# A change to a kernel

A Trainium2 kernel in raw Bass for eight cores. Each change is traced through the code before it is run; then its result is given, and at the end why.

## The inputs

The reference program's inputs, by name, type and shape, before any split over the cores:

~~~text
L0_attn_hidden_states: float32 [2, 4096, 2048]
L0_attn_Wq: float32 [2048, 2048]
L0_attn_Wk: float32 [2048, 512]
L0_attn_Wv: float32 [2048, 512]
L0_attn_Wo: float32 [2048, 2048]
L0_ffn_gate_w: int32 [8192, 2048]
L0_ffn_gate_scale: float32 [8192]
L0_ffn_up_w: int32 [8192, 2048]
L0_ffn_up_scale: float32 [8192]
L0_ffn_down_w: int32 [2048, 8192]
L0_ffn_down_scale: float32 [2048]
~~~

## The kernel

This version passes the check below.

~~~python
import contextlib
import numpy as np
import ml_dtypes
import concourse.bass as bass
import concourse.mybir as mybir
from concourse.bass_utils import run_bass_kernel_spmd
F32 = mybir.dt.float32
BF16 = mybir.dt.bfloat16
I32 = mybir.dt.int32
AF = mybir.ActivationFunctionType
ALU = mybir.AluOpType
AX = mybir.AxisListType
B, S, D = 2, 4096, 2048
HQ, HKV, HD = 16, 4, 128
NCORES = 8
T = 1024
HALO = 512
TK = T + HALO
KC = D // 128
IC = 8192 // 128
NQT = T // 128
EPS = 1e-5
BIG = 1.0e30
HALF = 32
FIN = 12
NIT = HQ * NQT
NPR = 8
LAG = 13
SB0 = 16512
KB = 1024
def build_nc():
    nc = bass.Bass("TRN2", target_bir_lowering=False)
    x_own = nc.dram_tensor("x_own", [KC, 128, T], F32, kind="ExternalInput")
    x_halo = nc.dram_tensor("x_halo", [128, KC * HALO], F32, kind="ExternalInput")
    x_res = nc.dram_tensor("x_res", [NQT, 128, D], F32, kind="ExternalInput")
    masks = nc.dram_tensor("masks", [128, 5 * 640], BF16, kind="ExternalInput")
    wq_os = nc.dram_tensor("wq_os", [HQ, 128, 2048], F32, kind="ExternalInput")
    wk_os = nc.dram_tensor("wk_os", [HKV, 128, 2048], F32, kind="ExternalInput")
    wv_ks = nc.dram_tensor("wv_ks", [KC, 128, 512], F32, kind="ExternalInput")
    wo_bs = nc.dram_tensor("wo_bs", [4, 128, HQ * 512], F32, kind="ExternalInput")
    wg_is = nc.dram_tensor("wg_is", [IC, 128, 2048], I32, kind="ExternalInput")
    wu_is = nc.dram_tensor("wu_is", [IC, 128, 2048], I32, kind="ExternalInput")
    wd_bs = nc.dram_tensor("wd_bs", [4, 16, 128, 2048], I32, kind="ExternalInput")
    gu_scl = nc.dram_tensor("gu_scl", [128, 128], F32, kind="ExternalInput")
    d_scl = nc.dram_tensor("d_scl", [128, D], F32, kind="ExternalInput")
    ident = nc.dram_tensor("ident", [128, 128], BF16, kind="ExternalInput")
    y_out = nc.dram_tensor("y", [NQT, 128, D], F32, kind="ExternalOutput")
    def at(name, cols, dt, off):
        return nc.alloc_sbuf_tensor_at(name, [128, cols], dt, offset=SB0 + off)
    xo = at("xo", KC * T, BF16, 0)
    xh = at("xh", KC * HALO, BF16, 32 * KB)
    wv = at("wv", KC * 512, BF16, 48 * KB)
    wk = at("wk", HKV * 2048, BF16, 64 * KB)
    vT = at("vT", 12 * 512, BF16, 80 * KB)
    kT = at("kT", HKV * TK, BF16, 92 * KB)
    qT = [at(f"qT{i}", 4 * T, BF16, (104 + 8 * i) * KB) for i in range(2)]
    wq_off = [120 + 4 * i for i in range(4)] + [176 + 4 * i for i in range(4)] + [64 + 4 * i for i in range(4)]
    wq = [at(f"wq{i}", 2048, BF16, wq_off[i] * KB) for i in range(12)]
    msk = at("msk", 5 * 640, BF16, 136 * KB)
    prb_off = [136 * KB + 6400 + 1280 * i for i in range(6)] + [192 * KB + 512 + 5120 + 1280 * i for i in range(2)]
    prb = [at(f"prb{i}", 640, BF16, prb_off[i]) for i in range(NPR)]
    pT_off = [150 * KB, 155 * KB, 192 * KB + 512]
    pT = [at(f"pT{i}", 5 * 512, BF16, pT_off[i]) for i in range(3)]
    attn = at("attn", HQ * T, BF16, 160 * KB)
    wo = [at(f"wo{i}", HQ * 512, BF16, (32 + 16 * i) * KB) for i in range(2)]
    s_off = [0, 8, 16, 24, 64, 72, 120, 128]
    Sx = [at(f"Sx{i}", D, F32, s_off[i] * KB) for i in range(NQT)]
    y1T = at("y1T", KC * T, BF16, 80 * KB)
    y1b = [at(f"y1b{i}", D, BF16, (112 + 4 * i) * KB) for i in range(2)]
    wgu = [at(f"wgu{i}", 2048, BF16, (136 + 4 * i) * KB) for i in range(5)]
    wd = [at("wd0", 2048, BF16, 112 * KB), at("wd1", 2048, BF16, 116 * KB),
          at("wd2", 2048, BF16, 156 * KB)]
    h_lo = at("h_lo", 16 * T, BF16, 160 * KB)
    h_hi = at("h_hi", 16 * T, BF16, 32 * KB)
    wdf_off = [80 + 4 * i for i in range(8)] + [136 + 4 * i for i in range(4)]
    wdf = [at(f"wdf{i}", 2048, BF16, wdf_off[i] * KB) for i in range(FIN)]
    o = 192 * KB
    gus = at("gus", 128, F32, o)
    dsc = at("dsc", D, F32, o + 512)
    idn = at("idn", 128, BF16, o + 8704)
    mins = [at(f"mins{i}", 1, F32, o + 8960 + 32 * i) for i in range(8)]
    sums = [at(f"sums{i}", 1, F32, o + 9216 + 32 * i) for i in range(8)]
    rec = [at(f"rec{i}", 1, F32, o + 9472 + 32 * i) for i in range(8)]
    bst = [at(f"bst{i}", 24, F32, o + 10112 + 96 * i) for i in range(8)]
    mv = [at(f"mv{i}", 2, F32, o + 10880 + 32 * i) for i in range(8)]
    sd = [at(f"sd{i}", 1, F32, o + 11136 + 32 * i) for i in range(8)]
    rs = [at(f"rs{i}", 1, F32, o + 11392 + 32 * i) for i in range(8)]
    nm = [at(f"nm{i}", 1, F32, o + 11648 + 32 * i) for i in range(8)]
    sil = [at(f"sil{i}", 512, F32, o + 11904 + 2048 * i) for i in range(2)]
    tmp = [at(f"tmp{i}", 512, F32, o + 11904 + 2048 * i) for i in range(2)]
    def hcols(c, a, n):
        half = h_lo if c < 16 else h_hi
        return half[:, T * (c % 16) + a:T * (c % 16) + a + n]
    with contextlib.ExitStack() as ctx:
        ps = [ctx.enter_context(nc.psum_tensor(f"ps{i}", [128, 1024], F32)) for i in range(4)]
        def bank(b):
            return ps[b // 2][:, 512 * (b % 2):512 * (b % 2) + 512]
        def sem(name):
            return ctx.enter_context(nc.semaphore(name))
        ld_xv = [sem(f"ld_xv{k}") for k in range(KC)]
        ld_wk = [sem(f"ld_wk{g}") for g in range(HKV)]
        ld_halo, ld_msk, ld_scl = sem("ld_halo"), sem("ld_msk"), sem("ld_scl")
        ld_wq = [sem(f"ld_wq{i}") for i in range(HQ)]
        ld_wo = [sem(f"ld_wo{i}") for i in range(2)]
        ld_xr = [[sem(f"ld_xr{b}_{i}") for i in range(NQT)] for b in range(4)]
        ld_tr = [sem(f"ld_tr{i}") for i in range(NQT)]
        ld_gu = [sem(f"ld_gu{i}") for i in range(5)]
        ld_wd = [sem(f"ld_wd{i}") for i in range(3)]
        ld_wf = [sem(f"ld_wf{i}") for i in range(FIN)]
        st_y = sem("st_y")
        pe_p, pe_sc, pe_pv, pe_q = sem("pe_p"), sem("pe_sc"), sem("pe_pv"), sem("pe_q")
        pe_wo, pe_g, pe_u, pe_wd, pe_dt, pe_f = (sem("pe_wo"), sem("pe_g"), sem("pe_u"), sem("pe_wd"),
                                                 sem("pe_dt"), sem("pe_f"))
        ve_p, ve_min, ve_rec, ve_pv = sem("ve_p"), sem("ve_min"), sem("ve_rec"), sem("ve_pv")
        po_nm = sem("po_nm")
        ld_pt = [sem(f"ld_pt{i}") for i in range(8)]
        ve_wo, ve_bn, ve_ag, ve_ep, ve_rs, ve_nm, ve_y1 = (sem("ve_wo"), sem("ve_bn"), sem("ve_ag"), sem("ve_ep"),
                                                           sem("ve_rs"), sem("ve_nm"), sem("ve_y1"))
        ve_cg, ve_h, ve_cd, ve_dx, ve_da, ve_cf = (sem("ve_cg"), sem("ve_h"), sem("ve_cd"), sem("ve_dx"),
                                                   sem("ve_da"), sem("ve_cf"))
        ac_p, ac_exp, ac_q, ac_sd, ac_y1, ac_sil = (sem("ac_p"), sem("ac_exp"), sem("ac_q"), sem("ac_sd"),
                                                    sem("ac_y1"), sem("ac_sil"))
        ve_fx, ve_fa, ve_fb, ve_fg, ve_fe, ve_fr, ve_fn, ve_y2 = (
            sem("ve_fx"), sem("ve_fa"), sem("ve_fb"), sem("ve_fg"), sem("ve_fe"), sem("ve_fr"), sem("ve_fn"),
            sem("ve_y2"))
        ac_fs, ac_y2 = sem("ac_fs"), sem("ac_y2")
        block = ctx.enter_context(nc.Block())
        wo_at = {96 + 3 * j + q: (j, q) for j in range(2) for q in range(3)}
        for j in range(NQT):
            wo_at[110 + 4 * j] = (j, 3)
            if j >= 2:
                wo_at.update({104 + 4 * j: (j, 0), 105 + 4 * j: (j, 1), 107 + 4 * j: (j, 2)})
        units = [(0, 0), (1, 0), (0, 1), (1, 1)] + [(i, tt) for i in range(2, IC) for tt in range(2)]
        done_at = {}
        for u, (i, tt) in enumerate(units):
            done_at[i] = u + 1
        NU = len(units)
        UH = 2 * HALF
        stages = [(0, b, list(range(8))) for b in range(4)] + [(1, b, list(range(8, 13))) for b in range(4)]
        slabs = [(d, b, s) for d, (_, b, ss) in enumerate(stages) for s in ss]
        first_slab = [min(w for w, x in enumerate(slabs) if x[0] == d) for d in range(8)]
        WA = 32
        NW = len(slabs)
        @block.tensor
        def _(t):
            def free(b, r):
                if b % 2 == 0:
                    t.wait_ge(ve_p, 4 * r + b // 2 + 1)
                else:
                    t.wait_ge(ac_p, 4 * r + b // 2 + 1)
            for k in range(KC):
                t.wait_ge(ld_xv[k], 32)
                for j in range(8):
                    mm = t.matmul(bank(j), xo[:, T * k + 128 * j:T * k + 128 * j + 128],
                                  wv[:, 512 * k:512 * k + 512], start=(k == 0), stop=(k == KC - 1))
                    if k == KC - 1:
                        mm.then_inc(pe_p, 1)
            for g in range(HKV):
                t.wait_ge(ld_wk[g], 16)
                for tt in range(2):
                    free(2 * g + tt, 0)
                    for k in range(KC):
                        mm = t.matmul(bank(2 * g + tt), wk[:, 2048 * g + 128 * k:2048 * g + 128 * k + 128],
                                      xo[:, T * k + 512 * tt:T * k + 512 * tt + 512],
                                      start=(k == 0), stop=(k == KC - 1))
                    mm.then_inc(pe_p, 1)
            t.wait_ge(ld_halo, 64)
            for j in range(4):
                free(j, 1)
                for k in range(KC):
                    mm = t.matmul(bank(j), xh[:, HALO * k + 128 * j:HALO * k + 128 * j + 128],
                                  wv[:, 512 * k:512 * k + 512], start=(k == 0), stop=(k == KC - 1))
                mm.then_inc(pe_p, 1)
            for g in range(HKV):
                free(4 + g, 1)
                for k in range(KC):
                    mm = t.matmul(bank(4 + g), wk[:, 2048 * g + 128 * k:2048 * g + 128 * k + 128],
                                  xh[:, HALO * k:HALO * k + HALO], start=(k == 0), stop=(k == KC - 1))
                mm.then_inc(pe_p, 1)
            for hh in range(4):
                t.wait_ge(ld_wq[hh], 16)
                for tt in range(2):
                    free(2 * hh + tt, 2)
                    for k in range(KC):
                        mm = t.matmul(bank(2 * hh + tt), wq[hh][:, 128 * k:128 * k + 128],
                                      xo[:, T * k + 512 * tt:T * k + 512 * tt + 512],
                                      start=(k == 0), stop=(k == KC - 1))
                    mm.then_inc(pe_p, 1)
            t.wait_ge(ld_msk, 32)
            for n in range(NIT + 11):
                if n < NIT:
                    g, qt, hh = n // 32, (n // 4) % 8, n % 4
                    if n < 4:
                        t.wait_ge(ve_p, 12 + n + 1)
                        t.wait_ge(ac_p, 12 + n + 1)
                    if n >= 32 and n % 32 < 4:
                        t.wait_ge(ac_q, 8 * (g - 1) + 2 * hh + 2)
                    if n >= 2:
                        t.wait_ge(ac_exp, n - 1)
                    ql = qT[g % 2][:, T * hh + 128 * qt:T * hh + 128 * qt + 128]
                    kb = TK * g + 128 * qt
                    mk = 640 * min(qt, 4)
                    sc = ps[n % 2]
                    t.matmul(sc[:, 0:512], ql, kT[:, kb:kb + 512], start=True, stop=False)
                    mw = 128 * max(4 - qt, 1)
                    t.matmul(sc[:, 0:mw], idn[:, :], msk[:, mk:mk + mw], start=False, stop=True)
                    t.matmul(sc[:, 512:640], ql, kT[:, kb + 512:kb + 640], start=True, stop=False)
                    t.matmul(sc[:, 512:640], idn[:, :], msk[:, mk + 512:mk + 640],
                             start=False, stop=True).then_inc(pe_sc, 1)
                if n >= LAG and n % 4 == LAG % 4 and n - LAG < NIT:
                    m = (n - LAG) // 4
                    g, qt = m // 8, m % 8
                    for r in range(4):
                        t.wait_ge(ld_pt[4 * (m % 2) + r], 16 * (m // 2 + 1))
                    if m >= 2:
                        t.wait_ge(ve_pv, m - 1)
                    else:
                        t.wait_ge(ve_p, 16)
                        t.wait_ge(ac_p, 16)
                    for b in range(5):
                        mm = t.matmul(bank(6 + m % 2), vT[:, 512 * (qt + b) + 128 * g:512 * (qt + b) + 128 * g + 128],
                                      pT[m % 3][:, 512 * b:512 * b + 512], start=(b == 0), stop=(b == 4))
                    mm.then_inc(pe_pv, 1)
                if n < 96:
                    u = n // 4
                    h, tt = 4 + u // 2, u % 2
                    if n % 8 == 0:
                        t.wait_ge(ld_wq[h], 16)
                    if n % 4 == 0:
                        if u < 2:
                            t.wait_ge(ve_p, 16)
                            t.wait_ge(ac_p, 16)
                        else:
                            t.wait_ge(ac_q, u - 1)
                    for k in range(4 * (n % 4), 4 * (n % 4) + 4):
                        mm = t.matmul(bank(4 + u % 2), wq[h % 12][:, 128 * k:128 * k + 128],
                                      xo[:, T * k + 512 * tt:T * k + 512 * tt + 512],
                                      start=(k == 0), stop=(k == KC - 1))
                    if n % 4 == 3:
                        mm.then_inc(pe_q, 1)
                if n in wo_at:
                    j, part = wo_at[n]
                    if n == 96:
                        t.wait_ge(ld_wo[0], 32)
                    if part == 0:
                        if j < 2:
                            t.wait_ge(ac_q, 23 + j)
                        else:
                            t.wait_ge(ve_wo, j - 1)
                    if n == NIT + 10:
                        t.wait_ge(ld_wo[1], 64)
                        t.wait_ge(ac_exp, NIT)
                        for h in range(12):
                            t.matmul(bank(0), attn[:, T * h:T * h + 128], wo[1][:, 512 * h:512 * h + 512],
                                     start=(h == 0), stop=False)
                    if part == 3:
                        t.wait_ge(ve_pv, 25 + j)
                    for h in range(4 * part, 4 * part + 4):
                        mm = t.matmul(bank(4 + j % 2), attn[:, T * h + 128 * j:T * h + 128 * j + 128],
                                      wo[0][:, 512 * h:512 * h + 512], start=(h == 0), stop=(h == HQ - 1))
                    if part == 3:
                        mm.then_inc(pe_wo, 1)
            for b in range(1, 4):
                t.wait_ge(ld_wo[b % 2], (64, 96, 128)[b - 1])
                for j in range(NQT):
                    if b == 1:
                        if j < 4:
                            t.wait_ge(ac_exp, NIT)
                        elif j < 6:
                            t.wait_ge(ve_wo, 3 + j)
                        else:
                            t.wait_ge(ve_pv, 25 + j)
                    else:
                        t.wait_ge(ve_wo, 8 * (b - 1) + j + 1)
                    for h in range(12 if (b, j) == (1, 0) else 0, HQ):
                        mm = t.matmul(bank(j), attn[:, T * h + 128 * j:T * h + 128 * j + 128],
                                      wo[b % 2][:, 512 * h:512 * h + 512], start=(h == 0), stop=(h == HQ - 1))
                    mm.then_inc(pe_wo, 1)
            def gate_up(lo, hi):
                for u in range(lo, hi):
                    i, tt = units[u]
                    if u < 2:
                        for j in range(4):
                            t.wait_ge(ld_tr[j], 16)
                    elif u == 2:
                        for j in range(4, 8):
                            t.wait_ge(ld_tr[j], 16)
                    t.wait_ge(ve_cg, 2 * i + 1)
                    if u < 4:
                        t.wait_ge(ve_wo, 24 + 2 * u + 1)
                    elif UH <= u < UH + 4:
                        t.wait_ge(ve_dx, 24 + 2 * (u - UH) + 1)
                    else:
                        t.wait_ge(ac_sil, u - 3)
                    for k in range(KC):
                        mm = t.matmul(bank(2 * (u % 4)), wgu[(2 * i) % 5][:, 128 * k:128 * k + 128],
                                      y1T[:, T * k + 512 * tt:T * k + 512 * tt + 512],
                                      start=(k == 0), stop=(k == KC - 1))
                    mm.then_inc(pe_g, 1)
                    t.wait_ge(ve_cg, 2 * i + 2)
                    if u < 4:
                        t.wait_ge(ve_wo, 24 + 2 * u + 2)
                    elif UH <= u < UH + 4:
                        t.wait_ge(ve_dx, 24 + 2 * (u - UH) + 2)
                    else:
                        t.wait_ge(ve_h, u - 3)
                    for k in range(KC):
                        mm = t.matmul(bank(2 * (u % 4) + 1), wgu[(2 * i + 1) % 5][:, 128 * k:128 * k + 128],
                                      y1T[:, T * k + 512 * tt:T * k + 512 * tt + 512],
                                      start=(k == 0), stop=(k == KC - 1))
                    mm.then_inc(pe_u, 1)
            def down(lo, hi, u_end):
                for d in range(lo, hi):
                    _, b, ss = stages[d]
                    for n, s in enumerate(ss):
                        w = first_slab[d] + n
                        t.wait_ge(ve_cd, w + 1)
                        for j in range(8):
                            if n == 0:
                                if d == lo:
                                    t.wait_ge(ve_h, u_end - 4 + j // 2 + 1)
                                else:
                                    t.wait_ge(ve_dx, 8 * (d - 1) + j + 1)
                            for c in range(4):
                                mm = t.matmul(bank(j), hcols((4 * s + c) % HALF, 128 * j, 128),
                                              wd[w % 3][:, 512 * c:512 * c + 512],
                                              start=(n == 0 and c == 0), stop=(n == len(ss) - 1 and c == 3))
                            if n == len(ss) - 1:
                                mm.then_inc(pe_dt, 1)
                            if n < len(ss) - 1 and j == 7:
                                mm.then_inc(pe_wd, 1)
            gate_up(0, UH)
            down(0, 4, UH)
            gate_up(UH, NU)
            down(4, 8, NU)
            for j in range(NQT):
                for b in range(4):
                    for s in range(3):
                        if j == 0:
                            t.wait_ge(ve_cf, 3 * b + s + 1)
                        if s == 0:
                            if j < 2:
                                t.wait_ge(ve_dx, 56 + 4 * j + b + 1)
                            else:
                                t.wait_ge(ve_fx, 4 * (j - 2) + b + 1)
                        for c in range(4):
                            mm = t.matmul(bank(4 * (j % 2) + b), hcols(20 + 4 * s + c, 128 * j, 128),
                                          wdf[3 * b + s][:, 512 * c:512 * c + 512],
                                          start=(s == 0 and c == 0), stop=(s == 2 and c == 3))
                    mm.then_inc(pe_f, 1)
        def slab_read(e, w):
            d, _, _ = slabs[w]
            if w == first_slab[d] + len(stages[d][2]) - 1:
                e.wait_ge(pe_dt, 8 * d + 8)
            else:
                e.wait_ge(pe_wd, w + 1 - d)
        @block.vector
        def _(v):
            def cen_gu(j):
                v.wait_ge(ld_gu[j % 5], 16 * (j // 5 + 1))
                v.tensor_scalar(wgu[j % 5][:, :], wgu[j % 5][:, :], -128.0, None, ALU.add).then_inc(ve_cg, 1)
            def cen_wd(w):
                v.wait_ge(ld_wd[w % 3], 16 * (w // 3 + 1))
                v.tensor_scalar(wd[w % 3][:, :], wd[w % 3][:, :], -128.0, None, ALU.add).then_inc(ve_cd, 1)
            def cen_wf(n):
                v.wait_ge(ld_wf[n], 16)
                v.tensor_scalar(wdf[n][:, :], wdf[n][:, :], -128.0, None, ALU.add).then_inc(ve_cf, 1)
            for j in range(0, 8, 2):
                v.wait_ge(pe_p, j + 1)
                v.tensor_copy(vT[:, 512 * (4 + j):512 * (4 + j) + 512], bank(j)).then_inc(ve_p, 1)
            for g in range(HKV):
                v.wait_ge(pe_p, 8 + 2 * g + 1)
                v.tensor_copy(kT[:, TK * g + HALO:TK * g + HALO + 512], bank(2 * g)).then_inc(ve_p, 1)
            for j in (0, 2):
                v.wait_ge(pe_p, 16 + j + 1)
                v.tensor_copy(vT[:, 512 * j:512 * j + 512], bank(j)).then_inc(ve_p, 1)
            for g in (0, 2):
                v.wait_ge(pe_p, 20 + g + 1)
                v.tensor_copy(kT[:, TK * g:TK * g + HALO], bank(4 + g)).then_inc(ve_p, 1)
            for hh in range(4):
                v.wait_ge(pe_p, 24 + 2 * hh + 1)
                v.tensor_scalar(qT[0][:, T * hh:T * hh + 512], bank(2 * hh), -1.0 / HD, None,
                                ALU.mult).then_inc(ve_p, 1)
            for n in range(NIT + 12):
                if n < NIT:
                    v.wait_ge(pe_sc, n + 1)
                    v.tensor_reduce(mins[n % 8][:, :], ps[n % 2][:, 0:640], AX.X, ALU.min).then_inc(ve_min, 1)
                if 1 <= n < NIT + 1:
                    m = n - 1
                    v.wait_ge(ac_exp, m + 1)
                    v.reciprocal(rec[m % 8][:, :], sums[m % 8][:, :]).then_inc(ve_rec, 1)
                if n > LAG and n % 4 == (LAG + 1) % 4 and n - LAG - 1 < NIT:
                    m = (n - LAG - 1) // 4
                    g, qt = m // 8, m % 8
                    v.wait_ge(pe_pv, m + 1)
                    out = attn[:, T * 4 * g:T * 4 * g + 4 * T].rearrange("p (h q) -> p h q", h=4)
                    v.tensor_copy(out[:, :, 128 * qt:128 * qt + 128],
                                  bank(6 + m % 2).rearrange("p (h q) -> p h q", h=4)).then_inc(ve_pv, 1)
                if n >= 111 and n % 4 == 3:
                    j = (n - 111) // 4
                    v.wait_ge(ld_xr[0][j], 16)
                    v.wait_ge(pe_wo, j + 1)
                    v.tensor_tensor(Sx[j][:, 0:512], Sx[j][:, 0:512], bank(4 + j % 2), ALU.add).then_inc(ve_wo, 1)
            for j in range(NQT):
                v.wait_ge(ve_wo, j + 1)
                v.bn_stats(bst[j][:, 0:6], Sx[j][:, 0:512]).then_inc(ve_bn, 1)
            for b in range(1, 3):
                for j in range(NQT):
                    v.wait_ge(ld_xr[b][j], 16)
                    v.wait_ge(pe_wo, 8 * b + j + 1)
                    sl = Sx[j][:, 512 * b:512 * b + 512]
                    v.tensor_tensor(sl, sl, bank(j), ALU.add).then_inc(ve_wo, 1)
                    v.wait_ge(ve_wo, 8 * b + j + 1)
                    v.bn_stats(bst[j][:, 6 * b:6 * b + 6], sl).then_inc(ve_bn, 1)
            for n in range(NQT + 2):
                if n < NQT:
                    v.wait_ge(ld_xr[3][n], 16)
                    v.wait_ge(pe_wo, 24 + n + 1)
                    sl = Sx[n][:, 1536:2048]
                    v.tensor_tensor(sl, sl, bank(n), ALU.add).then_inc(ve_wo, 1)
                    v.wait_ge(ve_wo, 24 + n + 1)
                    v.bn_stats(bst[n][:, 18:24], sl).then_inc(ve_bn, 1)
                    v.wait_ge(ve_bn, 24 + n + 1)
                    v.bn_aggr(mv[n][:, :], bst[n][:, :]).then_inc(ve_ag, 1)
                    v.wait_ge(ve_ag, n + 1)
                    v.tensor_scalar(sd[n][:, :], mv[n][:, 1:2], EPS, None, ALU.add).then_inc(ve_ep, 1)
                if 1 <= n < NQT + 1:
                    m = n - 1
                    v.wait_ge(ac_sd, m + 1)
                    v.reciprocal(rs[m][:, :], sd[m][:, :]).then_inc(ve_rs, 1)
                    v.wait_ge(ve_rs, m + 1)
                    v.scalar_tensor_tensor(nm[m][:, :], mv[m][:, 0:1], -1.0, rs[m][:, :], ALU.mult,
                                           ALU.mult).then_inc(ve_nm, 1)
                if n == 4:
                    cen_gu(0)
                    cen_gu(1)
                if n == 6:
                    cen_gu(2)
                    cen_gu(3)
                if n >= 2:
                    m = n - 2
                    v.wait_ge(ac_y1, m + 1)
                    v.tensor_scalar(Sx[m][:, :], Sx[m][:, :], rs[m][:, :], nm[m][:, :], ALU.mult,
                                    ALU.add).then_inc(ve_y1, 1)
            def h_units(lo, hi, last_slab):
                for u in range(lo, hi):
                    i, tt = units[u]
                    if u >= lo + 2 and u + 2 < hi:
                        cen_gu(u + 2)
                    if u == hi - 3:
                        cen_wd(last_slab)
                    if u == hi - 2:
                        cen_wd(last_slab + 1)
                    v.wait_ge(ac_sil, u + 1)
                    v.wait_ge(pe_u, u + 1)
                    v.scalar_tensor_tensor(hcols(i % HALF, 512 * tt, 512), bank(2 * (u % 4) + 1),
                                           gus[:, 64 + i:65 + i], sil[u % 2][:, :], ALU.mult,
                                           ALU.mult).then_inc(ve_h, 1)
            def evac(d, j, b):
                v.wait_ge(pe_dt, 8 * d + j + 1)
                if 8 * d + j >= 2:
                    v.wait_ge(ve_da, 8 * d + j - 1)
                v.tensor_tensor(tmp[j % 2][:, :], bank(j), dsc[:, 512 * b:512 * b + 512],
                                ALU.mult).then_inc(ve_dx, 1)
            def accum(d, j, b):
                sl = Sx[j][:, 512 * b:512 * b + 512]
                v.wait_ge(ve_dx, 8 * d + j + 1)
                v.tensor_tensor(sl, sl, tmp[j % 2][:, :], ALU.add).then_inc(ve_da, 1)
            def down(lo, hi):
                end = first_slab[hi - 1] + len(stages[hi - 1][2])
                nxt = first_slab[lo] + 2
                for d in range(lo, hi):
                    _, b, ss = stages[d]
                    last = first_slab[d] + len(ss) - 1
                    while nxt <= min(last + 1, end - 1):
                        cen_wd(nxt)
                        nxt += 1
                    if d == lo:
                        v.wait_ge(ve_h, UH if lo == 0 else NU)
                    evac(d, 0, b)
                    for j in range(1, 8):
                        evac(d, j, b)
                        accum(d, j - 1, b)
                        if j == 4 and nxt < end:
                            cen_wd(nxt)
                            nxt += 1
                    accum(d, 7, b)
                    if lo == 0 and d == 2:
                        for j in range(4):
                            cen_gu(64 + j)
                    if lo == 4:
                        for n in range(3 * (d - 4), 3 * (d - 4) + 3):
                            cen_wf(n)
            v.wait_ge(ld_scl, 32)
            h_units(0, UH, 0)
            down(0, 4)
            h_units(UH, NU, WA)
            down(4, 8)
            for j in range(NQT):
                for b in range(4):
                    n = 4 * j + b
                    sl = Sx[j][:, 512 * b:512 * b + 512]
                    v.wait_ge(pe_f, n + 1)
                    if n == 0:
                        v.wait_ge(ve_da, 64)
                    if n >= 2:
                        v.wait_ge(ve_fa, n - 1)
                    v.tensor_tensor(tmp[b % 2][:, :], bank(4 * (j % 2) + b), dsc[:, 512 * b:512 * b + 512],
                                    ALU.mult).then_inc(ve_fx, 1)
                    v.wait_ge(ve_fx, n + 1)
                    v.tensor_tensor(sl, sl, tmp[b % 2][:, :], ALU.add).then_inc(ve_fa, 1)
                    v.wait_ge(ve_fa, n + 1)
                    v.bn_stats(bst[j][:, 6 * b:6 * b + 6], sl).then_inc(ve_fb, 1)
                v.wait_ge(ve_fb, 4 * j + 4)
                v.bn_aggr(mv[j][:, :], bst[j][:, :]).then_inc(ve_fg, 1)
                v.wait_ge(ve_fg, j + 1)
                v.tensor_scalar(sd[j][:, :], mv[j][:, 1:2], EPS, None, ALU.add).then_inc(ve_fe, 1)
                v.wait_ge(ac_fs, j + 1)
                v.reciprocal(rs[j][:, :], sd[j][:, :]).then_inc(ve_fr, 1)
                v.wait_ge(ve_fr, j + 1)
                v.scalar_tensor_tensor(nm[j][:, :], mv[j][:, 0:1], -1.0, rs[j][:, :], ALU.mult,
                                       ALU.mult).then_inc(ve_fn, 1)
                v.wait_ge(ve_fn, j + 1)
                v.tensor_scalar(Sx[j][:, 0:1024], Sx[j][:, 0:1024], rs[j][:, :], nm[j][:, :], ALU.mult,
                                ALU.add).then_inc(ve_y2, 1)
        @block.scalar
        def _(s):
            for j in range(1, 8, 2):
                s.wait_ge(pe_p, j + 1)
                s.copy(vT[:, 512 * (4 + j):512 * (4 + j) + 512], bank(j)).then_inc(ac_p, 1)
            for g in range(HKV):
                s.wait_ge(pe_p, 8 + 2 * g + 2)
                s.copy(kT[:, TK * g + HALO + 512:TK * g + HALO + 1024], bank(2 * g + 1)).then_inc(ac_p, 1)
            for j in (1, 3):
                s.wait_ge(pe_p, 16 + j + 1)
                s.copy(vT[:, 512 * j:512 * j + 512], bank(j)).then_inc(ac_p, 1)
            for g in (1, 3):
                s.wait_ge(pe_p, 20 + g + 1)
                s.copy(kT[:, TK * g:TK * g + HALO], bank(4 + g)).then_inc(ac_p, 1)
            for hh in range(4):
                s.wait_ge(pe_p, 24 + 2 * hh + 2)
                s.activation(qT[0][:, T * hh + 512:T * hh + 1024], bank(2 * hh + 1), AF.Copy, bias=0.0,
                             scale=-1.0 / HD).then_inc(ac_p, 1)
            for n in range(NIT):
                if n >= 4 and n % 4 == 0 and n <= 96:
                    u = n // 4 - 1
                    h, tt = 4 + u // 2, u % 2
                    s.wait_ge(pe_q, u + 1)
                    s.activation(qT[(h // 4) % 2][:, T * (h % 4) + 512 * tt:T * (h % 4) + 512 * tt + 512],
                                 bank(4 + u % 2), AF.Copy, bias=0.0, scale=-1.0 / HD).then_inc(ac_q, 1)
                s.wait_ge(ve_min, n + 1)
                if n >= NPR:
                    s.wait_ge(ld_pt[n % 8], 16 * (n // 8))
                s.activation(prb[n % NPR][:, :], ps[n % 2][:, 0:640], AF.Exp, bias=mins[n % 8][:, :],
                             scale=-1.0, accum_out=sums[n % 8][:, :]).then_inc(ac_exp, 1)
            for n in range(NQT + 1):
                if n < NQT:
                    s.wait_ge(ve_ep, n + 1)
                    s.activation(sd[n][:, :], sd[n][:, :], AF.Sqrt).then_inc(ac_sd, 1)
                if n >= 1:
                    m = n - 1
                    s.wait_ge(ve_nm, m + 1)
                    if m >= 2:
                        s.wait_ge(ld_tr[m - 2], 16)
                    s.activation(y1b[m % 2][:, :], Sx[m][:, :], AF.Identity, bias=nm[m][:, :],
                                 scale=rs[m][:, :]).then_inc(ac_y1, 1)
            s.wait_ge(ld_scl, 32)
            for u in range(NU):
                i, tt = units[u]
                s.wait_ge(pe_g, u + 1)
                if u >= 2:
                    s.wait_ge(ve_h, u - 1)
                if u == UH:
                    s.wait_ge(ve_da, 32)
                s.activation(sil[u % 2][:, :], bank(2 * (u % 4)), AF.Silu, bias=0.0,
                             scale=gus[:, i:i + 1]).then_inc(ac_sil, 1)
            for j in range(NQT):
                s.wait_ge(ve_fe, j + 1)
                s.activation(sd[j][:, :], sd[j][:, :], AF.Sqrt).then_inc(ac_fs, 1)
                s.wait_ge(ve_fn, j + 1)
                s.activation(Sx[j][:, 1024:2048], Sx[j][:, 1024:2048], AF.Identity, bias=nm[j][:, :],
                             scale=rs[j][:, :]).then_inc(ac_y2, 1)
        @block.gpsimd
        def _(g):
            for k in range(KC):
                g.dma_start(wv[:, 512 * k:512 * k + 512], wv_ks[k, :, :]).then_inc(ld_xv[k], 16)
                g.dma_start(xo[:, T * k:T * k + T], x_own[k, :, :]).then_inc(ld_xv[k], 16)
            for i in range(HKV):
                g.dma_start(wk[:, 2048 * i:2048 * i + 2048], wk_os[i, :, :]).then_inc(ld_wk[i], 16)
            for i in range(4):
                g.dma_start(xh[:, 4 * HALO * i:4 * HALO * i + 4 * HALO],
                            x_halo[:, 4 * HALO * i:4 * HALO * i + 4 * HALO]).then_inc(ld_halo, 16)
            for h in range(8):
                g.dma_start(wq[h][:, :], wq_os[h, :, :]).then_inc(ld_wq[h], 16)
            g.wait_ge(pe_p, 24)
            for h in range(8, 12):
                g.dma_start(wq[h][:, :], wq_os[h, :, :]).then_inc(ld_wq[h], 16)
            for c in range(2):
                g.dma_start(wo[0][:, 4096 * c:4096 * c + 4096],
                            wo_bs[0, :, 4096 * c:4096 * c + 4096]).then_inc(ld_wo[0], 16)
            def xr(b, j):
                g.dma_start(Sx[j][:, 512 * b:512 * b + 512],
                            x_res[j, :, 512 * b:512 * b + 512]).then_inc(ld_xr[b][j], 16)
            for n in range(NIT):
                g.wait_ge(ve_rec, n + 1)
                g.tensor_scalar(prb[n % NPR][:, :], prb[n % NPR][:, :], rec[n % 8][:, :], 1.0, ALU.mult,
                                ALU.mult).then_inc(po_nm, 1)
                if n % 8 == 3 and n < 32:
                    h = 12 + n // 8
                    g.wait_ge(pe_p, 32)
                    g.dma_start(wq[h - 12][:, :], wq_os[h, :, :]).then_inc(ld_wq[h], 16)
                if n in (36, 43, 50, 57):
                    c = (n - 36) // 7
                    g.dma_start(wo[1][:, 2048 * c:2048 * c + 2048],
                                wo_bs[1, :, 2048 * c:2048 * c + 2048]).then_inc(ld_wo[1], 16)
                if n % 4 == 1 and 65 <= n < 97:
                    g.wait_ge(pe_q, 16)
                    xr((n - 65) // 8, 4 + (n - 65) // 4 % 2)
                if 99 <= n < 105:
                    g.wait_ge(pe_q, 24)
                    xr(0, (0, 1, 2, 3, 6, 7)[n - 99])
                if n % 3 == 0 and 108 <= n < 126:
                    xr(1, (0, 1, 2, 3, 6, 7)[(n - 108) // 3])
            g.wait_ge(pe_pv, 32)
            for i in range(8):
                g.wait_ge(ld_pt[i], 256)
            for b in range(2, 4):
                g.wait_ge(pe_wo, 8 * (b - 1))
                for c in range(4):
                    g.dma_start(wo[b % 2][:, 2048 * c:2048 * c + 2048],
                                wo_bs[b, :, 2048 * c:2048 * c + 2048]).then_inc(ld_wo[b % 2], 16)
                for j in (0, 1, 2, 3, 6, 7):
                    xr(b, j)
                if b == 2:
                    for j in range(2):
                        src = wg_is if j % 2 == 0 else wu_is
                        g.dma_start(wgu[j][:, :], src[j // 2, :, :]).then_inc(ld_gu[j], 16)
            for j in range(2, 5):
                src = wg_is if j % 2 == 0 else wu_is
                g.dma_start(wgu[j][:, :], src[j // 2, :, :]).then_inc(ld_gu[j], 16)
            def gu(j):
                i = (j - 5) // 2
                if (j - 5) % 2 == 0:
                    g.wait_ge(pe_g, done_at[i])
                    g.wait_ge(ve_h, 1)
                else:
                    g.wait_ge(pe_u, done_at[i])
                src = wg_is if j % 2 == 0 else wu_is
                g.dma_start(wgu[j % 5][:, :], src[j // 2, :, :]).then_inc(ld_gu[j % 5], 16)
            def wds(w):
                if w >= 3:
                    slab_read(g, w - 3)
                _, b, sl = slabs[w]
                g.dma_start(wd[w % 3][:, :], wd_bs[b, sl, :, :]).then_inc(ld_wd[w % 3], 16)
            for j in range(5, 2 * HALF):
                gu(j)
                if j == 2 * HALF - 4:
                    for w in range(3):
                        wds(w)
            for w in range(3, WA):
                wds(w)
                if 8 <= w < 13:
                    gu(2 * HALF + w - 8)
            for j in range(2 * HALF + 5, 2 * IC):
                gu(j)
                if j == 2 * IC - 4:
                    for w in range(WA, WA + 3):
                        wds(w)
            nf = 0
            for w in range(WA + 3, NW):
                wds(w)
                if w >= WA + 4 and nf < FIN:
                    if nf == 0:
                        g.wait_ge(pe_u, NU)
                    g.dma_start(wdf[nf][:, :], wd_bs[nf // 3, 13 + nf % 3, :, :]).then_inc(ld_wf[nf], 16)
                    nf += 1
        @block.sync
        def _(sy):
            sy.wait_ge(ld_xv[KC - 1], 32)
            sy.dma_start(msk[:, :], masks[:, :]).then_inc(ld_msk, 16)
            sy.dma_start(idn[:, :], ident[:, :]).then_inc(ld_msk, 16)
            for n in range(NIT):
                m = n // 4
                sy.wait_ge(po_nm, n + 1)
                if m >= 3:
                    sy.wait_ge(pe_pv, m - 2)
                out = pT[m % 3][:, :].rearrange("p (b h q) -> p b h q", b=5, h=4)
                sy.dma_start_transpose(out[:, :, n % 4, :], prb[n % NPR][:, :]).then_inc(ld_pt[n % 8], 16)
            sy.wait_ge(pe_pv, 32)
            for i in range(8):
                sy.wait_ge(ld_pt[i], 256)
            sy.dma_start(gus[:, :], gu_scl[:, :]).then_inc(ld_scl, 16)
            sy.dma_start(dsc[:, :], d_scl[:, :]).then_inc(ld_scl, 16)
            yv = y1T[:, :].rearrange("p (k q) -> p k q", k=KC)
            for j in range(NQT):
                sy.wait_ge(ac_y1, j + 1)
                sy.dma_start_transpose(yv[:, :, 128 * j:128 * j + 128], y1b[j % 2][:, :]).then_inc(ld_tr[j], 16)
            for j in range(NQT):
                sy.wait_ge(ve_y2, j + 1)
                sy.dma_start(y_out[j, :, 0:1024], Sx[j][:, 0:1024]).then_inc(st_y, 16)
                sy.wait_ge(ac_y2, j + 1)
                sy.dma_start(y_out[j, :, 1024:2048], Sx[j][:, 1024:2048]).then_inc(st_y, 16)
            sy.wait_ge(st_y, 32 * NQT)
    return nc
def _prep_shared(inp):
    Wq = np.asarray(inp["L0_attn_Wq"])
    Wk = np.asarray(inp["L0_attn_Wk"])
    Wv = np.asarray(inp["L0_attn_Wv"])
    Wo = np.asarray(inp["L0_attn_Wo"])
    Wg = np.asarray(inp["L0_ffn_gate_w"])
    Wu = np.asarray(inp["L0_ffn_up_w"])
    Wd = np.asarray(inp["L0_ffn_down_w"])
    gs = np.asarray(inp["L0_ffn_gate_scale"])
    us = np.asarray(inp["L0_ffn_up_scale"])
    ds = np.asarray(inp["L0_ffn_down_scale"])
    def oslab(W, oc):
        return np.ascontiguousarray(W.reshape(KC, 128, oc, 128).transpose(2, 1, 0, 3).reshape(oc, 128, KC * 128))
    def islab(W):
        return np.ascontiguousarray(W.reshape(IC, 128, KC, 128).transpose(0, 3, 2, 1).reshape(IC, 128, KC * 128))
    wo_bs = np.ascontiguousarray(Wo.reshape(HQ, 128, 4, 512).transpose(2, 1, 0, 3).reshape(4, 128, HQ * 512))
    wd_bs = np.ascontiguousarray(
        Wd.reshape(4, 512, 16, 4, 128).transpose(0, 2, 4, 3, 1).reshape(4, 16, 128, 2048))
    gu_scl = np.ascontiguousarray(np.concatenate([gs.reshape(IC, 128).T, us.reshape(IC, 128).T], axis=1))
    d_scl = np.ascontiguousarray(np.broadcast_to(ds[None, :], (128, D)))
    return dict(wq_os=oslab(Wq, HQ), wk_os=oslab(Wk, HKV), wv_ks=np.ascontiguousarray(Wv.reshape(KC, 128, 512)),
                wo_bs=wo_bs, wg_is=islab(Wg), wu_is=islab(Wu), wd_bs=wd_bs, gu_scl=gu_scl, d_scl=d_scl,
                ident=np.eye(128).astype(ml_dtypes.bfloat16))
def _mk_masks(part):
    r = np.arange(128)[:, None]
    c = np.arange(640)[None, :]
    band = (c > r) & (c <= r + 512)
    m = np.empty((5, 128, 640), np.float32)
    for qt in range(5):
        valid = band & (c >= 512 - 128 * qt) if part == 0 else band
        m[qt] = np.where(valid, 0.0, BIG)
    return np.ascontiguousarray(m.transpose(1, 0, 2).reshape(128, 5 * 640)).astype(ml_dtypes.bfloat16)
def _prep_core(x, c):
    b, part = c // 4, c % 4
    tok0 = T * part
    xb = np.asarray(x)[b]
    x_res = np.ascontiguousarray(xb[tok0:tok0 + T].reshape(NQT, 128, D))
    x_own = np.ascontiguousarray(xb[tok0:tok0 + T].T.reshape(KC, 128, T))
    halo = np.zeros((HALO, D), np.float32)
    if part:
        halo[:] = xb[tok0 - HALO:tok0]
    x_halo = np.ascontiguousarray(halo.T.reshape(KC, 128, HALO).transpose(1, 0, 2).reshape(128, KC * HALO))
    return dict(x_own=x_own, x_res=x_res, x_halo=x_halo, masks=_mk_masks(part))
def kernel(**inputs):
    shared = _prep_shared(inputs)
    x = inputs["L0_attn_hidden_states"]
    in_maps = []
    for c in range(NCORES):
        m = dict(shared)
        m.update(_prep_core(x, c))
        in_maps.append(m)
    nc = build_nc()
    res = run_bass_kernel_spmd(nc, in_maps, core_ids=list(range(NCORES)))
    out = np.empty((B, S, D), np.float32)
    for c in range(NCORES):
        b, part = c // 4, c % 4
        out[b, T * part:T * part + T, :] = np.asarray(res.results[c]["y"]).reshape(T, D)
    return out
~~~

## The check

Each version is built for the chip and then run in the instruction-level simulator with its race detector on. The run must end, and the outputs must be finite and agree with the reference within bounds. A version can fail by a data race, a semaphore race, a deadlock, NaN or inf, wrong values, a read of memory that it has not written, or a refusal by the build. The simulator fills memory that was never written with NaN and refuses most reads of bytes that still belong to an earlier tile. The race detector takes semaphore waits and drains, with what follows from them, as order. Queue order serves between TensorE's matmuls and transposes, except in the row-tile case below; on another engine it does not order a compute instruction's write after an earlier compute instruction's read, whatever the distance. It also counts as data races, when nothing orders them, two engines on one PSUM bank and 32-partition quadrant, reads included; two matmuls from different row tiles of one tiling mode into one bank and quadrant; and two Pool instructions in which different Q7 cores both read or both write the same 16 partitions, the cores being counted from each operand's start partition. A wait on an engine's compute instruction covers its earlier compute instructions. Most reads of SBUF or PSUM bytes last written under another tensor's name are refused, padding included.

## Change 1, to the kernel above

~~~diff
--- before.py
+++ after.py
@@ -82,11 +82,14 @@
     sums = [at(f"sums{i}", 1, F32, o + 9216 + 32 * i) for i in range(8)]
     rec = [at(f"rec{i}", 1, F32, o + 9472 + 32 * i) for i in range(8)]
     bst = [at(f"bst{i}", 24, F32, o + 10112 + 96 * i) for i in range(8)]
+    bsl = at("bsl", 30, F32, o + 8960)
+    eps = at("eps", 1, F32, o + 9088)
     mv = [at(f"mv{i}", 2, F32, o + 10880 + 32 * i) for i in range(8)]
     sd = [at(f"sd{i}", 1, F32, o + 11136 + 32 * i) for i in range(8)]
     rs = [at(f"rs{i}", 1, F32, o + 11392 + 32 * i) for i in range(8)]
     nm = [at(f"nm{i}", 1, F32, o + 11648 + 32 * i) for i in range(8)]
     sil = [at(f"sil{i}", 512, F32, o + 11904 + 2048 * i) for i in range(2)]
+    tmf = [at(f"tmf{i}", 512, F32, (112 + 2 * i) * KB) for i in range(4)]
     tmp = [at(f"tmp{i}", 512, F32, o + 11904 + 2048 * i) for i in range(2)]
     def hcols(c, a, n):
         half = h_lo if c < 16 else h_hi
@@ -120,10 +123,9 @@
                                                    sem("ve_da"), sem("ve_cf"))
         ac_p, ac_exp, ac_q, ac_sd, ac_y1, ac_sil = (sem("ac_p"), sem("ac_exp"), sem("ac_q"), sem("ac_sd"),
                                                     sem("ac_y1"), sem("ac_sil"))
-        ve_fx, ve_fa, ve_fb, ve_fg, ve_fe, ve_fr, ve_fn, ve_y2 = (
-            sem("ve_fx"), sem("ve_fa"), sem("ve_fb"), sem("ve_fg"), sem("ve_fe"), sem("ve_fr"), sem("ve_fn"),
-            sem("ve_y2"))
-        ac_fs, ac_y2 = sem("ac_fs"), sem("ac_y2")
+        ve_fx, ve_fa, ve_fb, ve_fg, ve_fr, ve_fn, ve_y2 = (
+            sem("ve_fx"), sem("ve_fa"), sem("ve_fb"), sem("ve_fg"), sem("ve_fr"), sem("ve_fn"), sem("ve_y2"))
+        ac_fs, ac_y2, po_fa = sem("ac_fs"), sem("ac_y2"), sem("po_fa")
         block = ctx.enter_context(nc.Block())
         wo_at = {96 + 3 * j + q: (j, q) for j in range(2) for q in range(3)}
         for j in range(NQT):
@@ -343,11 +345,21 @@
                                 t.wait_ge(ve_dx, 56 + 4 * j + b + 1)
                             else:
                                 t.wait_ge(ve_fx, 4 * (j - 2) + b + 1)
+                        if (j, b) == (NQT - 1, 3):
+                            continue
                         for c in range(4):
                             mm = t.matmul(bank(4 * (j % 2) + b), hcols(20 + 4 * s + c, 128 * j, 128),
                                           wdf[3 * b + s][:, 512 * c:512 * c + 512],
                                           start=(s == 0 and c == 0), stop=(s == 2 and c == 3))
-                    mm.then_inc(pe_f, 1)
+                    if (j, b) == (NQT - 1, 3):
+                        for q in range(2):
+                            for c in range(FIN):
+                                w = wdf[9 + c // 4][:, 512 * (c % 4) + 256 * q:512 * (c % 4) + 256 * q + 256]
+                                mm = t.matmul(bank(4 * (j % 2) + b)[:, 256 * q:256 * q + 256],
+                                              hcols(20 + c, 128 * j, 128), w, start=(c == 0), stop=(c == FIN - 1))
+                            mm.then_inc(pe_f, 1)
+                    else:
+                        mm.then_inc(pe_f, 1)
         def slab_read(e, w):
             d, _, _ = slabs[w]
             if w == first_slab[d] + len(stages[d][2]) - 1:
@@ -496,33 +508,53 @@
             down(0, 4)
             h_units(UH, NU, WA)
             down(4, 8)
-            for j in range(NQT):
-                for b in range(4):
-                    n = 4 * j + b
-                    sl = Sx[j][:, 512 * b:512 * b + 512]
-                    v.wait_ge(pe_f, n + 1)
-                    if n == 0:
-                        v.wait_ge(ve_da, 64)
-                    if n >= 2:
-                        v.wait_ge(ve_fa, n - 1)
-                    v.tensor_tensor(tmp[b % 2][:, :], bank(4 * (j % 2) + b), dsc[:, 512 * b:512 * b + 512],
-                                    ALU.mult).then_inc(ve_fx, 1)
-                    v.wait_ge(ve_fx, n + 1)
-                    v.tensor_tensor(sl, sl, tmp[b % 2][:, :], ALU.add).then_inc(ve_fa, 1)
-                    v.wait_ge(ve_fa, n + 1)
-                    v.bn_stats(bst[j][:, 6 * b:6 * b + 6], sl).then_inc(ve_fb, 1)
-                v.wait_ge(ve_fb, 4 * j + 4)
-                v.bn_aggr(mv[j][:, :], bst[j][:, :]).then_inc(ve_fg, 1)
-                v.wait_ge(ve_fg, j + 1)
-                v.tensor_scalar(sd[j][:, :], mv[j][:, 1:2], EPS, None, ALU.add).then_inc(ve_fe, 1)
+            NF = 4 * NQT
+            def stats(n):
+                j, b = n // 4, n % 4
+                v.wait_ge(po_fa, n + 1)
+                dst = bsl if j == NQT - 1 else bst[j]
+                v.bn_stats(dst[:, 6 * b:6 * b + 6], Sx[j][:, 512 * b:512 * b + 512]).then_inc(ve_fb, 1)
+            def norm(j):
+                v.wait_ge(ve_fb, 4 * j + 4 if j < NQT - 1 else 4 * j + 5)
+                v.bn_aggr(mv[j][:, :], bst[j][:, :] if j < NQT - 1 else bsl[:, :]).then_inc(ve_fg, 1)
                 v.wait_ge(ac_fs, j + 1)
                 v.reciprocal(rs[j][:, :], sd[j][:, :]).then_inc(ve_fr, 1)
                 v.wait_ge(ve_fr, j + 1)
                 v.scalar_tensor_tensor(nm[j][:, :], mv[j][:, 0:1], -1.0, rs[j][:, :], ALU.mult,
                                        ALU.mult).then_inc(ve_fn, 1)
-                v.wait_ge(ve_fn, j + 1)
-                v.tensor_scalar(Sx[j][:, 0:1024], Sx[j][:, 0:1024], rs[j][:, :], nm[j][:, :], ALU.mult,
-                                ALU.add).then_inc(ve_y2, 1)
+            for n in range(NF - 1):
+                j, b = n // 4, n % 4
+                v.wait_ge(pe_f, n + 1)
+                if n == 0:
+                    v.memset(eps[:, :], EPS)
+                    v.wait_ge(ve_da, 64)
+                if n >= 4:
+                    v.wait_ge(po_fa, n - 3)
+                v.tensor_tensor(tmf[n % 4][:, :], bank(4 * (j % 2) + b), dsc[:, 512 * b:512 * b + 512],
+                                ALU.mult).then_inc(ve_fx, 1)
+                if n >= 1:
+                    stats(n - 1)
+                    if b == 0:
+                        norm(j - 1)
+            last = Sx[NQT - 1]
+            v.wait_ge(po_fa, NF - 4)
+            for q in range(2):
+                a = 1536 + 256 * q
+                tq = tmf[3][:, 256 * q:256 * q + 256]
+                v.wait_ge(pe_f, NF + q)
+                v.tensor_tensor(tq, bank(7)[:, 256 * q:256 * q + 256], dsc[:, a:a + 256],
+                                ALU.mult).then_inc(ve_fx, 1)
+                if q == 0:
+                    stats(NF - 2)
+                v.wait_ge(ve_fx, NF + q)
+                v.tensor_tensor(last[:, a:a + 256], last[:, a:a + 256], tq, ALU.add).then_inc(ve_fa, 1)
+                v.wait_ge(ve_fa, q + 1)
+                v.bn_stats(bsl[:, 18 + 6 * q:24 + 6 * q], last[:, a:a + 256]).then_inc(ve_fb, 1)
+            norm(NQT - 1)
+            v.wait_ge(ve_fn, NQT)
+            for a in (0, 512, 1024):
+                yl = last[:, a:a + 512 if a < 1024 else 1280]
+                v.tensor_scalar(yl, yl, rs[NQT - 1][:, :], nm[NQT - 1][:, :], ALU.mult, ALU.add).then_inc(ve_y2, 1)
         @block.scalar
         def _(s):
             for j in range(1, 8, 2):
@@ -575,11 +607,15 @@
                 s.activation(sil[u % 2][:, :], bank(2 * (u % 4)), AF.Silu, bias=0.0,
                              scale=gus[:, i:i + 1]).then_inc(ac_sil, 1)
             for j in range(NQT):
-                s.wait_ge(ve_fe, j + 1)
-                s.activation(sd[j][:, :], sd[j][:, :], AF.Sqrt).then_inc(ac_fs, 1)
+                s.wait_ge(ve_fg, j + 1)
+                s.activation(sd[j][:, :], mv[j][:, 1:2], AF.Sqrt, bias=eps[:, :]).then_inc(ac_fs, 1)
                 s.wait_ge(ve_fn, j + 1)
-                s.activation(Sx[j][:, 1024:2048], Sx[j][:, 1024:2048], AF.Identity, bias=nm[j][:, :],
-                             scale=rs[j][:, :]).then_inc(ac_y2, 1)
+                for a, e in ((0, 1024), (1024, 2048)) if j < NQT - 1 else ((1280, 1664), (1664, 2048)):
+                    yl = Sx[j][:, a:e]
+                    s.activation(yl, yl, AF.Identity, bias=nm[j][:, :], scale=rs[j][:, :]).then_inc(ac_y2, 1)
+                    if j == NQT - 1:
+                        s.wait_ge(ac_y2, 2 * j + (1 if a == 1280 else 2))
+                        s.dma_start(y_out[j, :, a:e], yl).then_inc(st_y, 16)
         @block.gpsimd
         def _(g):
             for k in range(KC):
@@ -674,6 +710,11 @@
                         g.wait_ge(pe_u, NU)
                     g.dma_start(wdf[nf][:, :], wd_bs[nf // 3, 13 + nf % 3, :, :]).then_inc(ld_wf[nf], 16)
                     nf += 1
+            for n in range(4 * NQT - 1):
+                j, b = n // 4, n % 4
+                sl = Sx[j][:, 512 * b:512 * b + 512]
+                g.wait_ge(ve_fx, n + 1)
+                g.tensor_tensor(sl, sl, tmf[n % 4][:, :], ALU.add).then_inc(po_fa, 1)
         @block.sync
         def _(sy):
             sy.wait_ge(ld_xv[KC - 1], 32)
@@ -695,12 +736,15 @@
             for j in range(NQT):
                 sy.wait_ge(ac_y1, j + 1)
                 sy.dma_start_transpose(yv[:, :, 128 * j:128 * j + 128], y1b[j % 2][:, :]).then_inc(ld_tr[j], 16)
-            for j in range(NQT):
-                sy.wait_ge(ve_y2, j + 1)
-                sy.dma_start(y_out[j, :, 0:1024], Sx[j][:, 0:1024]).then_inc(st_y, 16)
-                sy.wait_ge(ac_y2, j + 1)
-                sy.dma_start(y_out[j, :, 1024:2048], Sx[j][:, 1024:2048]).then_inc(st_y, 16)
-            sy.wait_ge(st_y, 32 * NQT)
+            for j in range(NQT - 1):
+                for q in range(2):
+                    sy.wait_ge(ac_y2, 2 * j + q + 1)
+                    sy.dma_start(y_out[j, :, 1024 * q:1024 * q + 1024],
+                                 Sx[j][:, 1024 * q:1024 * q + 1024]).then_inc(st_y, 16)
+            for q, (a, e) in enumerate(((0, 512), (512, 1024), (1024, 1280))):
+                sy.wait_ge(ve_y2, q + 1)
+                sy.dma_start(y_out[NQT - 1, :, a:e], Sx[NQT - 1][:, a:e]).then_inc(st_y, 16)
+            sy.wait_ge(st_y, 16 * (2 * NQT + 3))
     return nc
 def _prep_shared(inp):
     Wq = np.asarray(inp["L0_attn_Wq"])
~~~

### Trace

1. The hunks, in order.
- New tensors `bsl` (30 fp32 at o+8960), `eps` (o+9088), `tmf[0..3]` (512 fp32 at 112, 114, 116, 118 KB).
- `ve_fe` is dropped, `po_fa` is added.
- TensorE: tile (j,b)=(7,3) becomes two groups of 12 matmuls, into `bank(7)` columns 0:256 and 256:512, each incrementing `pe_f`.
- VectorE: the final loop scales into `tmf[n % 4]`, with `stats`, `norm`, a memset of `eps`, and a two-half tail on `bank(7)`, `tmf[3]`, `Sx[7]`, `bsl`.
- ScalarE: Sqrt reads `mv[j]` with bias `eps`, waits on `ve_fg`; it normalises all of `Sx[0..6]` and columns 1280:2048 of `Sx[7]`, which it also stores.
- GpSimd: 31 adds of `tmf` into `Sx`, incrementing `po_fa`.
- Sync: new store loops; final `st_y` wait of 16·19.

2. Placement of `bsl` and `eps`. `bsl` takes bytes o+8960 to o+9080, over `mins[0..3]` (8960, 8992, 9024, 9056). `eps` takes o+9088 to o+9092, which is `mins[4]`. Are the Exp reads of `mins` finished first? VectorE runs `v.wait_ge(ac_exp, m + 1)` up to m=127, so 128, long before both new writes. `stats(28)`, `stats(29)`, `stats(30)` write `bsl` columns 0:6, 6:12, 12:18; the tail writes 18:24 and 24:30. All 30 columns carry the name `bsl` before `bn_aggr`, which waits for `ve_fb` at 4·7+5 = 33: 31 `stats` calls (n=0..30) plus 2 tail calls.

3. `eps` before its first read. `v.memset(eps[:, :], EPS)` has no increment. The Sqrt for j=0 waits `ve_fg` ≥ 1, raised by `bn_aggr` in `norm(0)`, a later VectorE instruction. The check states that a wait on an engine's compute instruction covers its earlier compute instructions, so the memset is ordered before the read.

4. `tmf` over `wd[0]` (112–116 KB) and `wd[1]` (116–120 KB). Slabs: 4·8 + 4·5 = 52, so NW=52; slab 51 uses `wd[0]`, slab 49 uses `wd[1]`. Can `tmf[0]` be written while TensorE still reads them? The write at n=0 follows `v.wait_ge(pe_f, n + 1)` = 1, a matmul after every `down` matmul, which covers them. The `cen_wd` writes precede the `evac` and `accum` instructions behind `v.wait_ge(ve_da, 64)`. `wdf` lies at 80–112 and 136–152 KB, clear of `tmf`. Every `tmf` slot is written whole before GpSimd reads it.

5. The `tmf` ring. GpSimd add n waits `ve_fx` ≥ n+1. The VectorE rewrite at n waits `po_fa` ≥ n−3: n=4 needs 1 (add 0, slot 0); n=17 needs 14 (add 13, slot 1); n=30 needs 27 (add 26, slot 2). The tail's `v.wait_ge(po_fa, NF - 4)` is 28, add 27, the last reader of slot 3. GpSimd operands `Sx` and `tmf` are SBUF fp32 from partition 0. Neighbouring adds touch different column blocks and different slots, each core on its own 16 partitions. The earlier `accum` writes to `Sx` are covered by `ve_fx`.

6. Normalisation for j<7. `stats(n)` waits `po_fa` ≥ n+1. `norm(0)` runs at n=4 after `stats(3)` and waits `ve_fb` ≥ 4; `norm(6)` runs at n=28 with `ve_fb` ≥ 28. ScalarE writes `Sx[j]` after `ve_fn` ≥ j+1, which follows the four `bn_stats` reads and the four adds. The Sqrt on `mv[j][:, 1:2]` gives sqrt(var + eps), the value of the removed add and Sqrt. No cycle appears: `norm(j)` waits `ac_fs` ≥ j+1, which needs `ve_fg` ≥ j+1, already raised, and ScalarE's previous wait `ve_fn` ≥ j, raised by `norm(j-1)`.

7. Bank reuse in the main part. TensorE waits `ve_fx` ≥ 4(j−2)+b+1: j=2,b=0 needs 1 (bank 0, read at n=0); j=7,b=3 needs 24, the read at n=23 (j=5, b=3, bank 4+3 = 7). That wait stands before the `continue`, so it still guards the first group into `bank(7)`.

8. The split tile on TensorE. `pe_f` counts n=0..30 to 31. For q=0, twelve matmuls write `bank(7)[:, 0:256]` and `mm.then_inc(pe_f, 1)` makes 32. For q=1, twelve matmuls write `bank(7)[:, 256:512]` and make 33. Operands: `hcols(20 + c, ...)` with c=0..11 gives 20..31, and `wdf[9 + c // 4]` gives 9..11 with chunk `c % 4`, matching 4s+c and 3b+s at b=3. The second `start` clears bits over the bank, not data, and the first group is complete, so the sums are right. Between the q=0 increment and the first q=1 matmul there is no `t.wait_ge`.

9. The tail on VectorE. For q=0: `v.wait_ge(pe_f, NF + q)` = 32, then `v.tensor_tensor(tq, bank(7)[:, 256 * q:256 * q + 256], ...)` reads columns 0:256 on all 128 partitions. Is this read ordered against the q=1 matmuls? The read waits for 32 only, which covers the q=0 group and earlier. The other waits before it, `po_fa` ≥ 28 and `ve_fb` among them, lead back to `pe_f` ≤ 31. The last TensorE wait is `ve_fx` ≥ 24, while this read raises `ve_fx` to 32, a value TensorE never waits for. So the read of columns 0:256 and the twelve writes to columns 256:512 have no order in either direction. `bank(7)` is `ps[3][:, 512:1024]`, 512 fp32, one 2 KiB bank, and both sides cover all four quadrants. The Trainium skill, "PSUM — Partial Sum Buffer", says that a different address in the same bank and quadrant still collides, and the check counts two engines on one bank and quadrant as a data race.

10. Remaining places. Tail q=1 waits `pe_f` ≥ 33, after the last matmul. `ve_fx` ≥ 32, 33 and `ve_fa` ≥ 1, 2 order the in-place add and `bn_stats`. The last three `tensor_scalar` calls cover 0:512, 512:1024, 1024:1280 after `ve_fn` ≥ 8; ScalarE covers 1280:1664 and 1664:2048, disjoint, and waits `ac_y2` ≥ 15 and 16 before its stores. Stores: 14 + 3 from Sync and 2 from ScalarE make 19, and 16·(2·8+3) = 304 = 16·19, the full total. Whether `bn_aggr` accepts a 30-column input and weighs 512- and 256-element groups by count, the Trainium skill does not say.

11. Weighing. The SBUF aliases, the `tmf` ring and all semaphore counts close. The pair in step 9, VectorE reading `bank(7)[:, 0:256]` and TensorE writing `bank(7)[:, 256:512]`, is unordered on every schedule, since no wait joins them. It is met before `norm(7)`, so it ranks above any value error from the five-group `bn_aggr`. A build refusal of that operand would come earlier, but no printed line shows one. The forecast is a data race, a PSUM bank conflict on bank 7.

Verdict before the run: it fails with a data race (chance of passing: 5 in 100).

### Result

The version failed with a data race.

~~~text
PsumBankConflict: PSUM bank conflict (core 0): DVE READ(ps3) and the earlier PE WRITE(ps3) both use PSUM bank 7, partitions 0-31, and nothing orders them: the earlier instruction is PE instruction #8236 and engine DVE is only synchronized with PE instructions through #8224.
Prior Instruction I-9552 :  PE Matmult out=[dt.float32@ps3_set+768:[[1024, 128], [1, 256]]] in=[dt.bfloat16@wdf11_110_set+1792:[[2048, 128], [1, 256]], dt.bfloat16@h_hi_98_set+16256:[[16384, 128], [1, 128]]] start_tensor_calc=False stop_tensor_calc=True tile_size=(128, 128) tile_position=(0, 0)  update:S[pe_f]++1
Current Instruction I-11687 : DVE TensorTensor out=[dt.float32@tmf3_185_set:[[512, 128], [1, 256]]] in=[dt.float32@ps3_set+512:[[1024, 128], [1, 256]], dt.float32@dsc_112_set+1536:[[2048, 128], [1, 256]]] op=AluOpType.mult  update:S[ve_fx]++1
~~~

## Trying a fix

Step 9 found it: DVE's READ at `ps3_set+512` is the tail's q=0 multiply, PE's WRITE at `ps3_set+768` closes the q=1 group, and #8224 to #8236 spans that group's twelve matmuls. The q=1 half needs another bank, one already drained.

~~~diff
--- before.py
+++ after.py
@@ -354,7 +354,9 @@
                     if (j, b) == (NQT - 1, 3):
                         for q in range(2):
+                            if q == 1:
+                                t.wait_ge(ve_fx, 4 * (NQT - 2) + 1)
                             for c in range(FIN):
                                 w = wdf[9 + c // 4][:, 512 * (c % 4) + 256 * q:512 * (c % 4) + 256 * q + 256]
-                                mm = t.matmul(bank(4 * (j % 2) + b)[:, 256 * q:256 * q + 256],
+                                mm = t.matmul(bank(7 * (1 - q))[:, 256 * q:256 * q + 256],
                                               hcols(20 + c, 128 * j, 128), w, start=(c == 0), stop=(c == FIN - 1))
                             mm.then_inc(pe_f, 1)
@@ -543,5 +545,5 @@
                 tq = tmf[3][:, 256 * q:256 * q + 256]
                 v.wait_ge(pe_f, NF + q)
-                v.tensor_tensor(tq, bank(7)[:, 256 * q:256 * q + 256], dsc[:, a:a + 256],
+                v.tensor_tensor(tq, bank(7 * (1 - q))[:, 256 * q:256 * q + 256], dsc[:, a:a + 256],
                                 ALU.mult).then_inc(ve_fx, 1)
                 if q == 0:
~~~

The q=1 group now fills bank 0 while VectorE reads bank 7. Bank 0 was last read at n=24, which raises `ve_fx` to 25, the new TensorE wait; that read needs only `pe_f` 25 and `po_fa` 21, so no cycle forms. The q=1 read still waits for `pe_f` 33. The remaining risk is a hidden fault behind the first, chiefly `bn_aggr` weighing groups of 512 and 256 elements. Chance of passing: 88 in 100.

The patched version passed the check.

The pass confirms the diagnosis in step 9 and that no second fault that the check sees stood behind it; the patched version was not run on a chip. The patch cures the fault and keeps the split and its early evacuation: the first half can still be read while TensorE fills the second. It adds only a TensorE wait before the second group. The forecast's "needs only `pe_f` 25 and `po_fa` 21" is false: `stats(22)` stands ahead in VectorE's queue and waits for `po_fa` 23, still without a cycle. Bank 3 behind `ve_fx` 28 would be another choice.

## Why change 1 failed

The rule comes from the check and the Trainium skill, "PSUM — Partial Sum Buffer": two engines must not use one bank and quadrant at once, even at different columns. Before the change `pe_f` rose for this tile only after its whole bank had been written, so the read it released had no later write beside it. By that page a run on a chip would go wrong whenever the two overlap: a `PSUM_COLLISION` error, status 1004, and mostly wrong read data (not run).

The trace in hindsight. Step 9 decided it, on the missing TensorE wait that step 8 set down. The doubt in step 10 about a 30-column `bn_aggr` over groups of 512 and 256 elements is settled for the check only: the build accepted it, and the patched version keeps those lines and stays within bounds in the simulator. Its behaviour on a chip is not run.

To carry over. When a matmul output is split into column halves so that evacuation can start early, check whether both halves lie in one PSUM bank and quadrant: a read released by the first half's increment is unordered against the second half's writes unless TensorE waits for that read or the read also waits for those writes.
